# A change to a kernel

A Trainium2 kernel in Tile. Each change is traced through the code before it is run; then its result is given, and at the end why.

## The inputs

From the reference program:

~~~python
kernel_name = 'mk_seq_preln_d1_jaxref_r4_43890f'
_drawn_inputs = setup_inputs
def setup_inputs(seed: int=0):
    np.random.seed(seed)
    _w = jnp.asarray
    def _L0_attn_setup():
        import jax, jax.numpy as jnp
        import numpy as np
        HEADS = 32
        key = jax.random.key(seed)
        ks = jax.random.split(key, 5)
        H = 1024
        B, S = (2, 512)
        w_scale = 1.0 / np.sqrt(H)
        return {'x': jax.random.normal(ks[0], (B, S, H), dtype=jnp.float32), 'attn_qkvw': jax.random.normal(ks[1], (H, 3 * H), dtype=jnp.float32) * w_scale, 'attn_qkvb': jax.random.normal(ks[2], (3 * H,), dtype=jnp.float32) * 0.02, 'attn_ow': jax.random.normal(ks[3], (H, H), dtype=jnp.float32) * w_scale, 'attn_ob': jax.random.normal(ks[4], (H,), dtype=jnp.float32) * 0.02}
    _L0_attn_in = _L0_attn_setup()
    def _L0_ffn_setup():
        import jax, jax.numpy as jnp
        import numpy as np
        D = 1024
        F = 2752
        B, S = (4, 512)
        key = jax.random.key(seed)
        k_x, k_g, k_u, k_d = jax.random.split(key, 4)
        scale = 0.02
        return {'x': jax.random.normal(k_x, (B, S, D), dtype=jnp.float32), 'W_gate': jax.random.normal(k_g, (F, D), dtype=jnp.float32) * scale, 'W_up': jax.random.normal(k_u, (F, D), dtype=jnp.float32) * scale, 'W_down': jax.random.normal(k_d, (D, F), dtype=jnp.float32) * scale}
    _L0_ffn_in = _L0_ffn_setup()
    _d = {'L0_attn_x': _L0_attn_in['x'], 'L0_attn_attn_qkvw': _L0_attn_in['attn_qkvw'], 'L0_attn_attn_qkvb': _L0_attn_in['attn_qkvb'], 'L0_attn_attn_ow': _L0_attn_in['attn_ow'], 'L0_attn_attn_ob': _L0_attn_in['attn_ob'], 'L0_ffn_W_gate': _L0_ffn_in['W_gate'], 'L0_ffn_W_up': _L0_ffn_in['W_up'], 'L0_ffn_W_down': _L0_ffn_in['W_down']}
    _x0 = _d['L0_attn_x']
    _d['L0_attn_x'] = jax.random.normal(jax.random.fold_in(jax.random.key(seed), 1), (2, 1024, 1024), dtype=_x0.dtype)
    del _x0
    return _d
def setup_inputs(seed=0):
    import zlib
    import numpy as np
    out = dict(_drawn_inputs(seed))
    spreads = {}
    factors = {'L0_attn_attn_qkvb': 2.756, 'L0_attn_attn_ob': 2.815}
    for name, (base, spread) in spreads.items():
        noise = np.random.default_rng([zlib.crc32(name.encode()), seed]).standard_normal(out[name].shape)
        drawn = base * np.exp(spread * noise) if base else spread * noise
        out[name] = jnp.asarray(drawn.astype(out[name].dtype))
    for name, factor in factors.items():
        out[name] = (out[name] * factor).astype(out[name].dtype)
    return out
~~~

## The kernel

This version passes the check below. Lines that stand in the diff are not repeated here, as marked.

~~~python
import math
from contextlib import ExitStack
import concourse.bass as bass
import concourse.tile as tile
from concourse import mybir
from concourse._compat import with_exitstack
from concourse.masks import make_identity
F32 = mybir.dt.float32
F32R = mybir.dt.float32r
AF = mybir.ActivationFunctionType
ALU = mybir.AluOpType
AX = mybir.AxisListType
P = 128
HEADS = 32
HD = 32
NH = 512
EPS = 1e-5
PART = 4
DRAM = bass.MemoryType.DRAM
class Steps:
    def __init__(self):
# ... lines 22 to 49 stand in the diff
    tc: tile.TileContext,
    x: bass.AP,
    w_qk: bass.AP,
    w_v: bass.AP,
    b_qk: bass.AP,
    b_v: bass.AP,
    w_o: bass.AP,
    b_o: bass.AP,
    w_gu: bass.AP,
    w_gu_tail: bass.AP,
    w_dn: bass.AP,
    out: bass.AP,
):
    nc = tc.nc
    B, S, H = x.shape
    G = w_qk.shape[0]
# ... lines 66 to 71 stand in the diff
    FT = F - NFULL * P
    assert 2 * FT == P
# ... lines 74 to 80 stand in the diff
    dram = ctx.enter_context(tc.tile_pool(name="dram", bufs=1, space=DRAM))
    psum = ctx.enter_context(tc.tile_pool(name="psum", bufs=1, space=bass.MemoryType.PSUM))
    def ltile(shape, tag, bufs, name, dt=F32):
        return lin.tile(shape, dt, tag=tag, bufs=bufs, name=name)
    def T(name):
# ... lines 86 to 97 stand in the diff
        return const.tile(shape, F32, tag=tag, bufs=bufs, name=name)
    ident = const.tile([P, P], F32, tag="ident", name="ident")
    make_identity(nc, ident)
# ... lines 101 to 128 stand in the diff
        sd = small([P, 1], "sd", 3, f"sd_{name}")
# ... lines 130 to 151 stand in the diff
            nc.sync.dma_start(tiles[t], x[b, t * P : (t + 1) * P, :])
        def norm(t):
# ... lines 154 to 176 stand in the diff
            ps = st[w, s]
            nc.tensor.matmul(
                ps, wqk[b, g][:, w, kc, :], xnT[b, s][:, kc, :], start=(kc == 0), stop=(kc == KC - 1)
            )
            if kc < KC - 1:
                return
            bias = bqk_t[:, w * G + g : w * G + g + 1]
            full = Sm(f"qf_{b}_{g}_{w}_{s}")
            if w == 0:
                nc.vector.tensor_scalar(full, ps, bias, SCALE, ALU.add, ALU.mult)
            else:
                nc.scalar.activation(full, ps, AF.Identity, bias=bias, scale=1.0)
            hi = Sm(f"hi_{b}_{g}_{w}_{s}", F32R)
# ... lines 190 to 199 stand in the diff
                    last = w == 1 and s == NS - 1 and kc == KC - 1
# ... lines 201 to 221 stand in the diff
            nc.tensor.matmul(
                st["ps"],
                xnT[b, t // TB][:, kc, (t % TB) * P : (t % TB + 1) * P],
                st["w"][kc // 4][:, kc % 4, :],
                start=(kc == 0),
                stop=(kc == KC - 1),
            )
            if kc < KC - 1:
# ... lines 230 to 246 stand in the diff
            nc.gpsimd.memset(t[:, kt, :, 1, :], 1.0)
# ... lines 248 to 286 stand in the diff
                nc.tensor.matmul(
                    ps[:, s * NH : (s + 1) * NH],
                    self.q[i][:, qt * P : (qt + 1) * P],
                    self.k[i][:, s * NH : (s + 1) * NH],
                    start=True,
                    stop=True,
                )
            c = i * NT + qt
            nc.vector.tensor_reduce(self.nm[:, c : c + 1], ps, AX.X, ALU.max, negate=True)
        def spread(self):
# ... lines 297 to 309 stand in the diff
                nc.tensor.matmul(
                    ps[:, s * NH : (s + 1) * NH],
                    self.k[i][:, kt * P : (kt + 1) * P],
                    self.q[i][:, s * NH : (s + 1) * NH],
# ... lines 314 to 361 stand in the diff
            nxt = pairs[k + 1] if k + 1 < len(pairs) else None
            rows = []
# ... lines 364 to 478 stand in the diff
            if kc == 0:
                st["ps", which] = lps(f"pg_{b}_{blk}_{c}_{which}")
            ps = st["ps", which]
            nc.tensor.matmul(
                ps, w[:, which, kc, :], st["xT"][:, kc, :], start=(kc == 0), stop=(kc == KC - 1)
            )
            if kc < KC - 1:
                return
            if which == 0:
                sg = Sm(f"sg_{b}_{blk}_{c}")
                if tail:
                    nc.scalar.activation(sg[FT:], ps[:FT], AF.Silu)
# ... lines 491 to 516 stand in the diff
            if ci == 0:
                st["pd"] = lps(f"pd_{b}_{blk}_{pi}_{hf}_{t}")
            r = slice(FT, P) if c == NFULL else slice(0, P)
# ... lines 520 to 539 stand in the diff
        for c in chunks:
            if c % PART == 0:
                q.add(lambda pi=c // PART: alloc_h(pi))
# ... lines 543 to 602 stand in the diff
    from concourse.bass_utils import run_bass_kernel_spmd
    x = np.ascontiguousarray(inputs["L0_attn_x"])
    qkvw = np.asarray(inputs["L0_attn_attn_qkvw"])
    qkvb = np.asarray(inputs["L0_attn_attn_qkvb"])
    ow = np.asarray(inputs["L0_attn_attn_ow"])
    ob = np.ascontiguousarray(inputs["L0_attn_attn_ob"])
    wg = np.asarray(inputs["L0_ffn_W_gate"])
    wu = np.asarray(inputs["L0_ffn_W_up"])
    wd = np.asarray(inputs["L0_ffn_W_down"])
    H = x.shape[-1]
    F = wg.shape[0]
    G = KC = H // P
    NF = F // P
    gu = np.stack([wg, wu])
    arrays = {
        "in_x": x,
        "in_w_qk": np.ascontiguousarray(
            qkvw[:, : 2 * H].reshape(KC, P, 2, G, P).transpose(3, 1, 2, 0, 4)
        ),
        "in_w_v": np.ascontiguousarray(
            qkvw[:, 2 * H :].reshape(KC, P, H).transpose(1, 0, 2)
        ),
        "in_b_qk": np.ascontiguousarray(qkvb[: 2 * H].reshape(2 * G, P).T),
        "in_b_v": np.ascontiguousarray(qkvb[2 * H :]),
        "in_w_o": np.ascontiguousarray(ow.reshape(KC, P, H).transpose(1, 0, 2)),
        "in_b_o": ob,
        "in_w_gu": np.ascontiguousarray(
            gu[:, : NF * P].reshape(2, NF, P, KC, P).transpose(1, 4, 0, 3, 2)
        ),
        "in_w_gu_tail": np.ascontiguousarray(
            gu[:, NF * P :].reshape(2, F - NF * P, KC, P).transpose(3, 2, 0, 1)
        ).reshape(P, KC, 2 * (F - NF * P)),
        "in_w_dn": np.ascontiguousarray(wd.T),
    }
    nc = bacc.Bacc("TRN2", target_bir_lowering=False, num_devices=1, dynamic_dma_scratch_size=1024)
    args = [
        nc.dram_tensor(name, a.shape, mybir.dt.from_np(a.dtype), kind="ExternalInput").ap()
        for name, a in arrays.items()
    ]
    args.append(nc.dram_tensor("out_0", x.shape, F32, kind="ExternalOutput").ap())
    with tile.TileContext(nc) as tc:
        preln_block_kernel(tc, *args)
    r = run_bass_kernel_spmd(nc, [arrays], core_ids=[0])
    return r.results[0]["out_0"]
~~~

## The check

Each version is built for the chip and then run in the instruction-level simulator with its race detector on. The run must end, and the outputs must be finite and agree with the reference within bounds. A version can fail by a data race, a semaphore race, a deadlock, NaN or inf, wrong values, a read of memory that it has not written, or a refusal by the build. The simulator fills memory that was never written with NaN and refuses most reads of bytes that still belong to an earlier tile. Tile gives a tile its slot at its first write; tiles of one tag take their slots in the order in which the code first writes them, while other ready work may be reordered; a deadlock over slots is found when the kernel is built. The race detector takes semaphore waits and drains, with what follows from them, as order. Queue order serves between TensorE's matmuls and transposes, except in the row-tile case below; on another engine it does not order a compute instruction's write after an earlier compute instruction's read, whatever the distance. It also counts as data races, when nothing orders them, two engines on one PSUM bank and 32-partition quadrant, reads included; two matmuls from different row tiles of one tiling mode into one bank and quadrant; and two Pool instructions in which different Q7 cores both read or both write the same 16 partitions, the cores being counted from each operand's start partition. A wait on an engine's compute instruction covers its earlier compute instructions. Most reads of SBUF or PSUM bytes last written under another tensor's name are refused, padding included.

## Change 1, to the kernel above

~~~diff
--- before.py
+++ after.py
@@ -22,28 +22,59 @@
         self.items = []
     def add(self, fn, cost=0.0, needs=None, gives=None):
         self.items.append((fn, cost, needs, gives))
+    def slack(self, cost):
+        self.items.append((lambda: None, cost, None, None))
     @property
     def cost(self):
         return sum(i[1] for i in self.items)
-def interleave(done, *queues):
-    at = [0] * len(queues)
-    spent = [0.0] * len(queues)
-    total = [max(q.cost, 1e-9) for q in queues]
-    while True:
-        left = [i for i, q in enumerate(queues) if at[i] < len(q.items)]
-        if not left:
-            return
-        for i in sorted(left, key=lambda i: spent[i] / total[i]):
-            fn, cost, needs, gives = queues[i].items[at[i]]
-            if needs is None or needs in done:
-                fn()
-                at[i] += 1
-                spent[i] += cost
-                if gives is not None:
-                    done.add(gives)
-                break
-        else:
-            raise RuntimeError("the steps wait for each other")
+class Emitter:
+    def __init__(self):
+        self.done = set()
+        self.clock = 0.0
+        self.put_off = []
+    def later(self, delay, fn, gives=None):
+        self.put_off.append((self.clock + delay, len(self.put_off), fn, gives))
+    def settle(self, everything=False):
+        while True:
+            due = [p for p in self.put_off if p is not None and (everything or p[0] <= self.clock)]
+            if not due:
+                return
+            first = min(due, key=lambda p: p[:2])
+            self.put_off[self.put_off.index(first)] = None
+            first[2]()
+            if first[3] is not None:
+                self.done.add(first[3])
+    def run(self, *queues, side=()):
+        spent = {id(q): 0.0 for q in (*side, *queues)}
+        total = {id(q): max(q.cost, 1e-9) for q in (*side, *queues)}
+        while any(q.items for q in queues):
+            left = [q for q in (*side, *queues) if q.items]
+            for q in sorted(left, key=lambda q: spent[id(q)] / total[id(q)]):
+                fn, cost, needs, gives = q.items[0]
+                if needs is None or needs in self.done:
+                    q.items.pop(0)
+                    fn()
+                    spent[id(q)] += cost
+                    self.clock += cost
+                    if gives is not None:
+                        self.done.add(gives)
+                    self.settle()
+                    break
+            else:
+                waiting = [p for p in self.put_off if p is not None]
+                assert waiting, ("the steps wait for each other", [q.items[0][2] for q in left])
+                self.clock = min(p[0] for p in waiting)
+                self.settle()
+class Stream:
+    def __init__(self, bufs):
+        self.bufs, self.loads, self.at = bufs, [], 0
+    def next(self):
+        if self.at < len(self.loads):
+            self.at += 1
+            self.loads[self.at - 1]()
+    def begin(self):
+        for _ in range(self.bufs):
+            self.next()
 @with_exitstack
 def preln_block_kernel(
     ctx: ExitStack,
@@ -66,6 +97,7 @@
     KC = H // P
     NT = S // P
     NS = S // NH
+    NHF = H // NH
     TB = NH // P
     NFULL = w_gu.shape[0]
     F = w_dn.shape[0]
@@ -74,7 +106,8 @@
     HPG = P // HD
     PAIRS = HEADS // 2
     SCALE = 1.0 / math.sqrt(HD)
-    MM4, MM1 = 853.0, 213.0
+    MM4, MM1 = 855.0, 230.0
+    QTR = 4
     const = ctx.enter_context(tc.tile_pool(name="const", bufs=1))
     lin = ctx.enter_context(tc.tile_pool(name="lin", bufs=1))
     att = ctx.enter_context(tc.tile_pool(name="att", bufs=1))
@@ -86,12 +119,16 @@
         return ltile([P, KC, NH], "T", 2, name)
     def D(name):
         return ltile([P, 4, NH], "D", 3, name)
+    def Hs(name):
+        return ltile([P, 4, NH], "H", 2, name)
     def W(name):
         return ltile([P, 2, KC, P], "W", 2, name)
     def X(name):
         return ltile([P, H], "X", 6, name)
     def Sm(name, dt=F32):
         return ltile([P, NH], "S" if dt == F32 else "Sr", 3, name, dt)
+    def Pt(name):
+        return att.tile([P, S], F32, tag="p", bufs=8, name=name)
     def lps(name, shape=(P, NH)):
         return psum.tile(list(shape), F32, tag="lin", bufs=2, name=name)
     def small(shape, tag, bufs, name):
@@ -101,28 +138,24 @@
     eps_t = const.tile([P, 1], F32, tag="eps", name="eps_t")
     nc.vector.memset(eps_t, EPS)
     bqk_t = const.tile([P, 2 * G], F32, tag="bqk", name="bqk_t")
-    nc.sync.dma_start(bqk_t, b_qk)
-    bo_t = const.tile([P, H], F32, tag="bo", name="bo_t")
-    nc.sync.dma_start(bo_t, b_o.partition_broadcast(P))
+    def dtile(shape, name):
+        return dram.tile(shape, F32, tag=name, name=name)
     dq = {
-        (b, g, w, hl): dram.tile([P, S], F32, tag=f"dq{b}_{g}_{w}_{hl}", name=f"dq{b}_{g}_{w}_{hl}")
+        (b, g, w): dtile([P, 4, S], f"dq{b}_{g}_{w}")
         for b in range(B)
         for g in range(G)
         for w in range(2)
-        for hl in range(2)
     }
-    dv = {
-        (b, hf): dram.tile([S, NH], F32, tag=f"dv{b}_{hf}", name=f"dv{b}_{hf}")
-        for b in range(B)
-        for hf in range(H // NH)
-    }
-    dctx = [dram.tile([H, S], F32, tag=f"dctx{b}", name=f"dctx{b}") for b in range(B)]
-    dsum = [dram.tile([HEADS, S], F32, tag=f"dsum{b}", name=f"dsum{b}") for b in range(B)]
-    drec = [dram.tile([HEADS, S], F32, tag=f"drec{b}", name=f"drec{b}") for b in range(B)]
-    done = set()
-    def layernorm(src, dst, name):
-        st = small([P, H // NH, nc.vector.BN_STATS_DIM], "st", 3, f"st_{name}")
-        for i in range(H // NH):
+    dv = {(b, hf): dtile([S, NH], f"dv{b}_{hf}") for b in range(B) for hf in range(NHF)}
+    dctx = {(b, i): dtile([H // QTR, S], f"dctx{b}_{i}") for b in range(B) for i in range(QTR)}
+    dsum = {(b, i): dtile([HEADS // QTR, S], f"dsum{b}_{i}") for b in range(B) for i in range(QTR)}
+    drec = {(b, i): dtile([HEADS // QTR, S], f"drec{b}_{i}") for b in range(B) for i in range(QTR)}
+    em = Emitter()
+    wst = Stream(2)
+    dst = Stream(3)
+    def layernorm(src, dst_, name):
+        st = small([P, NHF, nc.vector.BN_STATS_DIM], "st", 3, f"st_{name}")
+        for i in range(NHF):
             nc.vector.bn_stats(st[:, i, :], src[:, i * NH : (i + 1) * NH])
         mv = small([P, nc.vector.BN_AGGR_DIM], "mv", 3, f"mv_{name}")
         nc.vector.bn_aggr(mv, st.rearrange("p a b -> p (a b)"))
@@ -130,22 +163,22 @@
         nc.scalar.activation(sd, mv[:, 1:2], AF.Sqrt, bias=eps_t, scale=1.0)
         rstd = small([P, 1], "rstd", 3, f"rstd_{name}")
         nc.vector.reciprocal(rstd, sd)
-        nc.vector.tensor_scalar(dst, src, mv[:, 0:1], rstd, ALU.subtract, ALU.mult)
+        nc.vector.tensor_scalar(dst_, src, mv[:, 0:1], rstd, ALU.subtract, ALU.mult)
     def transpose_steps(q, dstT, src, t, name):
         def go(hf):
             pt = lps(f"pt_{name}_{hf}", (P, 4, P))
             for i in range(4):
                 kc = hf * 4 + i
                 nc.tensor.transpose(pt[:, i, :], src()[:, kc * P : (kc + 1) * P], ident)
-            dst = dstT()[:, hf * 4 : hf * 4 + 4, t * P : (t + 1) * P]
+            d = dstT()[:, hf * 4 : hf * 4 + 4, t * P : (t + 1) * P]
             if hf % 2 == 0:
-                nc.vector.tensor_copy(dst, pt)
+                nc.vector.tensor_copy(d, pt)
             else:
-                nc.scalar.copy(dst, pt)
+                nc.scalar.copy(d, pt)
         for hf in range(KC // 4):
-            q.add(lambda hf=hf: go(hf), 600.0)
+            q.add(lambda hf=hf: go(hf), 860.0)
     xnT = {}
-    def ln1_steps(q, b):
+    def ln1(b):
         tiles = {}
         def load(t):
             tiles[t] = X(f"x_{b}_{t}")
@@ -154,23 +187,27 @@
             layernorm(tiles[t], tiles[t], f"a{b}_{t}")
         def alloc(s):
             xnT[b, s] = T(f"xnT_{b}_{s}")
-        for t in range(NT + 3):
-            if t < NT:
-                q.add(lambda t=t: load(t))
-            if 0 <= t - 2 < NT:
-                q.add(lambda t=t - 2: norm(t))
-            if 0 <= t - 3 < NT:
-                u = t - 3
-                if u % TB == 0:
-                    q.add(lambda s=u // TB: alloc(s))
-                transpose_steps(
-                    q, lambda s=u // TB: xnT[b, s], lambda u=u: tiles[u], u % TB, f"a{b}_{u}"
-                )
+        def turn(q, u):
+            if u % TB == 0:
+                q.add(lambda: alloc(u // TB))
+            transpose_steps(
+                q, lambda: xnT[b, u // TB], lambda: tiles[u], u % TB, f"a{b}_{u}"
+            )
+        return load, norm, turn
     wqk = {}
-    def load_wqk(b, g):
-        wqk[b, g] = W(f"wqk_{b}_{g}")
-        nc.sync.dma_start(wqk[b, g], w_qk[g])
-    def qk_steps(q, b, g, load_next):
+    def plan_wqk(b, g):
+        def load():
+            wqk[b, g] = W(f"wqk_{b}_{g}")
+            nc.sync.dma_start(wqk[b, g], w_qk[g])
+        wst.loads.append(load)
+    def qk_steps(q, b, g):
+        plan_wqk(b, g)
+        def store(w, s, hl, part):
+            rows = dq[b, g, w][:, :, s * NH : (s + 1) * NH].rearrange("p (a c) n -> p a c n", a=2)
+            rows = rows[:, hl, :, :] if w == 0 else rows[:, :, hl, :]
+            src = part.bitcast(F32)
+            dup = bass.AP(src.tensor, src.offset, [src.ap[0], [0, 2], src.ap[1]])
+            nc.sync.dma_start(rows, dup)
         def project(w, s, kc, st={}):
             if kc == 0:
                 st[w, s] = lps(f"pq_{b}_{g}_{w}_{s}")
@@ -190,10 +227,11 @@
             nc.gpsimd.tensor_copy(hi, full)
             lo = Sm(f"lo_{b}_{g}_{w}_{s}", F32R)
             nc.gpsimd.tensor_tensor(lo, full, hi.bitcast(F32), ALU.subtract)
-            for hl, part in ((0, hi), (1, lo)):
-                nc.sync.dma_start(
-                    dq[b, g, w, hl][:, s * NH : (s + 1) * NH], part.bitcast(F32)
-                )
+            last = w == 1 and s == NS - 1
+            em.later(4000.0, lambda: store(w, s, 0, hi))
+            em.later(5500.0, lambda: store(w, s, 1, lo), ("qk", b, g) if last else None)
+            if last:
+                wst.next()
         for w in range(2):
             for s in range(NS):
                 for kc in range(KC):
@@ -201,21 +239,21 @@
                     q.add(
                         lambda w=w, s=s, kc=kc: project(w, s, kc),
                         MM4,
-                        gives=("qk", b, g) if last else None,
+                        gives=("proj", b, g) if last else None,
                     )
-        if load_next is not None:
-            q.add(load_next)
     def v_steps(q, b, hf):
-        st = {}
-        def load():
-            cols = slice(hf * NH, (hf + 1) * NH)
-            st["w"] = []
-            for i in range(KC // 4):
-                w = D(f"wv_{b}_{hf}_{i}")
-                nc.sync.dma_start(w, w_v[:, 4 * i : 4 * i + 4, cols])
-                st["w"].append(w)
-            st["b"] = Sm(f"bv_{b}_{hf}")
+        st = {"w": {}}
+        cols = slice(hf * NH, (hf + 1) * NH)
+        def load_w(i):
+            st["w"][i] = D(f"wv_{b}_{hf}_{i}")
+            nc.sync.dma_start(st["w"][i], w_v[:, 4 * i : 4 * i + 4, cols])
+        for i in range(KC // 4):
+            dst.loads.append(lambda i=i: load_w(i))
+        def load_b():
+            st["b"] = small([P, NH], "bv", 1, f"bv_{b}_{hf}")
             nc.sync.dma_start(st["b"], b_v[cols].partition_broadcast(P))
+        def store(t, vv):
+            nc.sync.dma_start(dv[b, hf][t * P : (t + 1) * P, :], vv)
         def project(t, kc):
             if kc == 0:
                 st["ps"] = lps(f"pvv_{b}_{hf}_{t}")
@@ -230,17 +268,17 @@
                 return
             vv = Sm(f"vv_{b}_{hf}_{t}")
             nc.vector.tensor_tensor(vv, st["ps"], st["b"], ALU.add)
-            nc.sync.dma_start(dv[b, hf][t * P : (t + 1) * P, :], vv)
-        q.add(load)
+            last = t == NT - 1
+            em.later(3000.0, lambda: store(t, vv), ("v", b, hf) if last else None)
+            if last:
+                for _ in range(KC // 4):
+                    dst.next()
+        q.add(load_b)
         for t in range(NT):
             for kc in range(KC):
-                last = t == NT - 1 and kc == KC - 1
-                q.add(
-                    lambda t=t, kc=kc: project(t, kc), MM4, gives=("v", b, hf) if last else None
-                )
-    vt = {}
+                q.add(lambda t=t, kc=kc: project(t, kc), MM4)
     vones = [
-        const.tile([P, NT, HPG, 2, HD], F32, tag=f"vones{i}", name=f"vones{i}") for i in range(2)
+        const.tile([P, NT, 2, 2, HD], F32, tag=f"vones{i}", name=f"vones{i}") for i in range(2)
     ]
     for t in vones:
         for kt in range(NT):
@@ -248,39 +286,27 @@
     class Pair:
         def __init__(self, b, n):
             self.b, self.n, self.g = b, n, (2 * n) // HPG
-            self.hf = self.g // (G // 2)
+            self.hf = self.g // (G // NHF)
             self.name = f"{b}_{n}"
-        def load(self):
-            b, g = self.b, self.g
-            self.q, self.k = [], []
+            self.v = vones[(b * PAIRS + n) % 2]
+            self.q, self.k, self.m, self.p = [], [], [None, None], {}
+        def load(self, i):
+            r = ((2 * self.n + i) % HPG) * HD
+            for w, tag, to in ((0, "qs", self.q), (1, "ks", self.k)):
+                t = att.tile([P, S], F32R, tag=tag, bufs=4, name=f"{tag}_{self.name}_{i}")
+                src = dq[self.b, self.g, w][r : r + HD, :, :].rearrange("d c n -> (d c) n")
+                nc.sync.dma_start(t.bitcast(F32), src)
+                to.append(t)
+        def load_v(self):
             for i in range(2):
-                r = ((2 * self.n + i) % HPG) * HD
-                for w, order, tag, to in ((0, (0, 0, 1, 1), "qs", self.q), (1, (0, 1, 0, 1), "ks", self.k)):
-                    t = att.tile([P, S], F32R, tag=tag, bufs=4, name=f"{tag}_{self.name}_{i}")
-                    for blk, hl in enumerate(order):
-                        nc.sync.dma_start(
-                            t[blk * HD : (blk + 1) * HD, :].bitcast(F32),
-                            dq[b, g, w, hl][r : r + HD, :],
-                        )
-                    to.append(t)
-        def load_v(self):
-            b, g = self.b, self.g
-            if (b, g) in vt:
-                return
-            t = vones[(b * G + g) % 2]
-            c = (g % (G // 2)) * P
-            for j in range(HPG):
+                c = ((2 * self.n + i) * HD) % NH
                 nc.sync.dma_start(
-                    t[:, :, j, 0, :],
-                    dv[b, self.hf][:, c + j * HD : c + (j + 1) * HD].rearrange(
-                        "(c p) n -> p c n", p=P
-                    ),
+                    self.v[:, :, i, 0, :],
+                    dv[self.b, self.hf][:, c : c + HD].rearrange("(c p) n -> p c n", p=P),
                 )
-            vt[b, g] = t
         def start(self):
             self.nm = small([P, HD], "nm", 2, f"nm_{self.name}")
             nc.gpsimd.memset(self.nm, 0.0)
-            self.p = {}
         def rows(self, i, qt):
             ps = psum.tile([P, S], F32, tag="s", bufs=2, name=f"s_{self.name}_{i}_{qt}")
             for s in range(NS):
@@ -297,13 +323,15 @@
             nmT = small([P, HD], "nmT", 2, f"nmT_{self.name}")
             nc.vector.transpose(nmT, self.nm)
             dm = dram.tile([HD, P], F32, tag="dm", bufs=3, name=f"dm_{self.name}")
-            nc.sync.dma_start(dm.rearrange("i (a c) -> a i c", c=HD), nmT)
-            self.m = []
-            for i in range(2):
-                m = att.tile([P, S], F32, tag="m", bufs=4, name=f"m_{self.name}_{i}")
+            def store():
+                nc.sync.dma_start(dm.rearrange("i (a c) -> a i c", c=HD), nmT)
+            def load(i):
+                self.m[i] = att.tile([P, S], F32, tag="m", bufs=4, name=f"m_{self.name}_{i}")
                 src = dm[i * NT : (i + 1) * NT, :].rearrange("i c -> (i c)")
-                nc.sync.dma_start(m, src.partition_broadcast(P))
-                self.m.append(m)
+                nc.sync.dma_start(self.m[i], src.partition_broadcast(P))
+            em.later(3000.0, store)
+            em.later(6500.0, lambda: load(0))
+            em.later(6600.0, lambda: load(1), ("max", self.b, self.n))
         def columns(self, i, kt):
             ps = psum.tile([P, S], F32, tag="s", bufs=2, name=f"t_{self.name}_{i}_{kt}")
             for s in range(NS):
@@ -314,48 +342,49 @@
                     start=True,
                     stop=True,
                 )
-            p = att.tile([P, S], F32, tag="p", bufs=5, name=f"p_{self.name}_{i}_{kt}")
+            p = Pt(f"p_{self.name}_{i}_{kt}")
             nc.vector.tensor_tensor(p, ps, self.m[i], ALU.add)
             nc.scalar.activation(p, p, AF.Exp)
             self.p[i, kt] = p
-        def values(self, kt, s):
-            if kt == 0 and s == 0:
+        def values(self, kt):
+            if kt == 0:
                 self.acc = psum.tile([P, NS, NH], F32, tag="acc", bufs=1, name=f"acc_{self.name}")
-            v = vt[self.b, self.g]
-            for i in range(2):
-                j = (2 * self.n + i) % HPG
-                lhsT = v[:, kt, j, :, :].rearrange("p a n -> p (a n)")
-                nc.tensor.matmul(
-                    self.acc[i * 2 * HD : (i + 1) * 2 * HD, s, :],
-                    lhsT,
-                    self.p[i, kt][:, s * NH : (s + 1) * NH],
-                    start=(kt == 0),
-                    stop=(kt == NT - 1),
-                )
+            for s in range(NS):
+                for i in range(2):
+                    nc.tensor.matmul(
+                        self.acc[i * 2 * HD : (i + 1) * 2 * HD, s, :],
+                        self.v[:, kt, i, :, :].rearrange("p a n -> p (a n)"),
+                        self.p[i, kt][:, s * NH : (s + 1) * NH],
+                        start=(kt == 0),
+                        stop=(kt == NT - 1),
+                    )
         def finish(self):
             cs = att.tile([P, S], F32, tag="cs", bufs=1, name=f"cs_{self.name}")
             nc.scalar.copy(cs, self.acc.rearrange("p a b -> p (a b)"))
-            for i in range(2):
-                h, r = 2 * self.n + i, 2 * i * HD
-                nc.sync.dma_start(dctx[self.b][h * HD : (h + 1) * HD, :], cs[r : r + HD, :])
-                nc.sync.dma_start(dsum[self.b][h : h + 1, :], cs[r + HD : r + HD + 1, :])
+            part, n = divmod(self.n, PAIRS // QTR)
+            def store(i):
+                h, r = 2 * n + i, 2 * i * HD
+                nc.sync.dma_start(dctx[self.b, part][h * HD : (h + 1) * HD, :], cs[r : r + HD, :])
+                nc.sync.dma_start(dsum[self.b, part][h : h + 1, :], cs[r + HD : r + HD + 1, :])
+            em.later(2500.0, lambda: store(0))
+            em.later(2600.0, lambda: store(1), ("ctx", self.b, self.n))
     def attention_steps():
         pairs = [Pair(b, n) for b in range(B) for n in range(PAIRS)]
         queues = []
+        RUN = 2
+        def prep(q, p):
+            q.add(lambda: p.load(0), needs=("qk", p.b, p.g))
+            q.add(lambda: p.load(1))
+            q.add(p.start)
         def row_steps(p):
-            out_ = []
-            for i in range(2):
-                for qt in range(NT):
-                    out_.append((lambda i=i, qt=qt: p.rows(i, qt), 2 * MM1))
-            return out_
-        def prep(q, p):
-            q.add(p.load, needs=("qk", p.b, p.g))
-            q.add(p.start)
+            return [(i, qt) for i in range(2) for qt in range(NT)]
         first = Steps()
         prep(first, pairs[0])
-        for fn, cost in row_steps(pairs[0]):
-            first.add(fn, cost)
+        first.add(pairs[0].load_v, needs=("v", 0, 0))
+        for i, qt in row_steps(pairs[0]):
+            first.add(lambda i=i, qt=qt: pairs[0].rows(i, qt), 2 * MM1)
         first.add(pairs[0].spread)
+        first.slack(9000.0)
         queues.append(first)
         for k, p in enumerate(pairs):
             q = Steps()
@@ -364,115 +393,164 @@
             if nxt is not None:
                 prep(q, nxt)
                 rows = row_steps(nxt)
-            q.add(p.load_v, needs=("v", p.b, p.hf))
             cols = [(kt, i) for kt in range(NT) for i in range(2)]
-            vals = []
+            ready, spread = [], False
             for c, (kt, i) in enumerate(cols):
+                if c == 4 and nxt is not None:
+                    q.add(nxt.load_v, needs=("v", nxt.b, nxt.hf))
                 for _ in range(2 if c > 1 else 0):
                     if rows:
-                        fn, cost = rows.pop(0)
-                        q.add(fn, cost)
+                        j, qt = rows.pop(0)
+                        q.add(lambda p=nxt, j=j, qt=qt: p.rows(j, qt), 2 * MM1)
                         if not rows:
-                            q.add(nxt.spread)
-                q.add(lambda p=p, i=i, kt=kt: p.columns(i, kt), 2 * MM1)
-                if c >= 3:
-                    vkt, vs = divmod(c - 3, 2)
-                    q.add(lambda p=p, a=vkt, s=vs: p.values(a, s), 2 * MM4 / 2)
-            for c in range(len(cols) - 3, len(cols)):
-                vkt, vs = divmod(c, 2)
-                q.add(lambda p=p, a=vkt, s=vs: p.values(a, s), 2 * MM4 / 2)
-            q.add(p.finish, gives=("ctx", p.b, p.n))
+                            spread = True
+                q.add(
+                    lambda p=p, i=i, kt=kt: p.columns(i, kt),
+                    2 * MM1,
+                    needs=("max", p.b, p.n) if c == 0 else None,
+                )
+                if spread and c >= 10:
+                    q.add(nxt.spread)
+                    spread = False
+                if i == 1:
+                    ready.append(kt)
+                if i == 0 and len(ready) == RUN:
+                    for v in ready:
+                        q.add(lambda p=p, v=v: p.values(v), 2 * MM4)
+                    ready = []
+            q.slack(1500.0)
+            for v in ready:
+                q.add(lambda p=p, v=v: p.values(v), 2 * MM4)
+            q.add(p.finish)
             queues.append(q)
         return queues
-    def recip_steps(q, b):
-        def go():
-            cols = HEADS * S // P
-            sm = small([P, cols], "sums", 1, f"sums_{b}")
+    ctxT = {}
+    def prep_ctx(b):
+        q = Steps()
+        def recip(i):
+            cols = HEADS // QTR * S // P
+            sm = small([P, cols], "sums", 2, f"sums_{b}_{i}")
             flat = lambda d: d.rearrange("h s -> (h s)").rearrange("(p c) -> p c", p=P)
-            nc.sync.dma_start(sm, flat(dsum[b]))
-            rc = small([P, cols], "recs", 1, f"recs_{b}")
-            nc.vector.reciprocal(rc, sm)
-            nc.sync.dma_start(flat(drec[b]), rc)
-        q.add(go, needs=("ctx", b, PAIRS - 1))
+            nc.sync.dma_start(sm, flat(dsum[b, i]))
+            rc = small([P, cols], "recs", 2, f"recs_{b}_{i}")
+            def go():
+                nc.vector.reciprocal(rc, sm)
+                nc.sync.dma_start(flat(drec[b, i]), rc)
+            em.later(4000.0, go, ("rec", b, i))
+        def alloc(blk):
+            ctxT[b, blk] = T(f"ctx_{b}_{blk}")
+        def load(blk, i):
+            cols = slice(blk * NH, (blk + 1) * NH)
+            n = KC // QTR
+            part = ctxT[b, blk][:, i * n : (i + 1) * n, :]
+            nc.sync.dma_start(part, dctx[b, i][:, cols].rearrange("(g p) n -> p g n", p=P))
+            rec = Pt(f"rec_{b}_{blk}_{i}").rearrange("p (g n) -> p g n", g=n)
+            for j in range(HPG):
+                src = drec[b, i][:, cols].rearrange("(g j) n -> j g n", j=HPG)
+                nc.sync.dma_start(
+                    rec[j * HD : (j + 1) * HD, :, :], src[j].partition_broadcast(HD)
+                )
+            nc.gpsimd.tensor_tensor(part, part, rec, ALU.mult)
+        per = PAIRS // QTR
+        for i in range(QTR):
+            q.add(lambda i=i: recip(i), needs=("ctx", b, (i + 1) * per - 1))
+            if i == 0:
+                q.add(lambda: alloc(0), needs=("proj", B - 1, G - 1) if b == 0 else ("oproj", b - 1, NS - 1))
+            q.add(lambda i=i: load(0, i), needs=("rec", b, i), gives=("prep", b, 0, i))
+        for blk in range(1, NS):
+            q.add(lambda blk=blk: alloc(blk), needs=("oproj", b, blk - 1))
+            for i in range(QTR):
+                q.add(lambda blk=blk, i=i: load(blk, i), gives=("prep", b, blk, i))
+        return q
     def oproj_steps(q, b, blk, st):
-        c0 = blk * NH
-        def load():
-            st["c"] = T(f"ctx_{b}_{blk}")
-            nc.sync.dma_start(
-                st["c"], dctx[b][:, c0 : c0 + NH].rearrange("(g p) n -> p g n", p=P)
-            )
-            for i in range(2):
-                r = D(f"rec_{b}_{blk}_{i}")
-                for j in range(HPG):
-                    src = drec[b][:, c0 : c0 + NH].rearrange("(g j) n -> j g n", j=HPG)
-                    nc.sync.dma_start(
-                        r[j * HD : (j + 1) * HD, :, :],
-                        src[j, i * 4 : i * 4 + 4, :].partition_broadcast(HD),
-                    )
-                part = st["c"][:, i * 4 : i * 4 + 4, :]
-                nc.gpsimd.tensor_tensor(part, part, r, ALU.mult)
+        st["w"] = {}
+        def load_w(hf, i):
+            st["w"][hf, i] = D(f"wo_{b}_{blk}_{hf}_{i}")
+            nc.sync.dma_start(st["w"][hf, i], w_o[:, 4 * i : 4 * i + 4, hf * NH : (hf + 1) * NH])
+        for hf in range(NHF):
+            for i in range(KC // 4):
+                dst.loads.append(lambda hf=hf, i=i: load_w(hf, i))
+        def load_b(hf):
+            st["bo", hf] = Sm(f"bo_{b}_{blk}_{hf}")
+            nc.sync.dma_start(st["bo", hf], b_o[hf * NH : (hf + 1) * NH].partition_broadcast(P))
         def load_x(t):
             u = blk * TB + t
             st["x", t] = X(f"x1_{b}_{u}")
             nc.sync.dma_start(st["x", t], x[b, u * P : (u + 1) * P, :])
-            nc.gpsimd.tensor_tensor(st["x", t], st["x", t], bo_t, ALU.add)
-        def load_w(hf):
-            st["w"] = []
-            for i in range(KC // 4):
-                w = D(f"wo_{b}_{blk}_{hf}_{i}")
-                nc.sync.dma_start(w, w_o[:, 4 * i : 4 * i + 4, hf * NH : (hf + 1) * NH])
-                st["w"].append(w)
+            for hf in range(NHF):
+                xs = st["x", t][:, hf * NH : (hf + 1) * NH]
+                nc.gpsimd.tensor_tensor(xs, xs, st["bo", hf], ALU.add)
         def project(hf, t, g):
             if g == 0:
                 st["ps"] = lps(f"po_{b}_{blk}_{hf}_{t}")
             nc.tensor.matmul(
                 st["ps"],
-                st["c"][:, g, t * P : (t + 1) * P],
-                st["w"][g // 4][:, g % 4, :],
+                ctxT[b, blk][:, g, t * P : (t + 1) * P],
+                st["w"][hf, g // 4][:, g % 4, :],
                 start=(g == 0),
                 stop=(g == G - 1),
             )
             if g == G - 1:
                 xs = st["x", t][:, hf * NH : (hf + 1) * NH]
                 nc.vector.tensor_tensor(xs, st["ps"], xs, ALU.add)
-        def norm(t):
-            st["n", t] = X(f"xn2_{b}_{blk}_{t}")
-            layernorm(st["x", t], st["n", t], f"f{b}_{blk}_{t}")
+                if t == TB - 1:
+                    for _ in range(KC // 4):
+                        dst.next()
         def alloc():
             st["xT"] = T(f"xn2T_{b}_{blk}")
-        q.add(load)
+        def turn(t):
+            transpose_steps(q, lambda: st["xT"], lambda: st["n", t], t, f"f{b}_{blk}_{t}")
+        for hf in range(NHF):
+            q.add(lambda hf=hf: load_b(hf))
         for t in range(TB):
             q.add(lambda t=t: load_x(t))
-        for hf in range(H // NH):
-            q.add(lambda hf=hf: load_w(hf))
+        q.slack(6000.0)
+        n = KC // QTR
+        for hf in range(NHF):
             for t in range(TB):
                 for g in range(G):
-                    q.add(lambda hf=hf, t=t, g=g: project(hf, t, g), MM4)
-                if hf == 1 and t > 0:
+                    needs = ("prep", b, blk, g // n) if hf == 0 and t == 0 and g % n == 0 else None
+                    q.add(lambda hf=hf, t=t, g=g: project(hf, t, g), MM4, needs=needs)
+                if hf == NHF - 1:
+                    q.add(lambda t=t: norm2(b, blk, t, st))
                     if t == 1:
                         q.add(alloc)
-                    q.add(lambda t=t - 1: norm(t))
-                    if t > 1:
-                        transpose_steps(
-                            q, lambda: st["xT"], lambda t=t - 2: st["n", t], t - 2, f"f{b}_{blk}_{t - 2}"
-                        )
-        transpose_steps(
-            q, lambda: st["xT"], lambda: st["n", TB - 2], TB - 2, f"f{b}_{blk}_{TB - 2}"
-        )
-        q.add(lambda: norm(TB - 1))
-        transpose_steps(
-            q, lambda: st["xT"], lambda: st["n", TB - 1], TB - 1, f"f{b}_{blk}_{TB - 1}"
-        )
+                    if t > 0:
+                        turn(t - 1)
+        q.add(lambda: None, gives=("oproj", b, blk))
+        q.slack(6000.0)
+        turn(TB - 1)
+        q.slack(1500.0)
+    def norm2(b, blk, t, st):
+        st["n", t] = X(f"xn2_{b}_{blk}_{t}")
+        layernorm(st["x", t], st["n", t], f"f{b}_{blk}_{t}")
     chunks = list(range(NFULL + 1))
     parts = [chunks[i : i + PART] for i in range(0, len(chunks), PART)]
-    def load_gu(st, b, blk, c):
-        w = W(f"gu_{b}_{blk}_{c}")
-        if c < NFULL:
-            nc.sync.dma_start(w, w_gu[c])
-        else:
-            nc.sync.dma_start(w[:, 0, :, :], w_gu_tail)
-        st["gu", c] = w
     def ffn_steps(q, b, blk, st):
+        def load_gu(c):
+            w = W(f"gu_{b}_{blk}_{c}")
+            if c < NFULL:
+                nc.sync.dma_start(w, w_gu[c])
+            else:
+                nc.sync.dma_start(w[:, 0, :, :], w_gu_tail)
+            st["gu", c] = w
+        def load_d(pi, hf):
+            part = parts[pi]
+            w = D(f"wd_{b}_{blk}_{pi}_{hf}")
+            r0 = part[0] * P
+            cols = slice(hf * NH, (hf + 1) * NH)
+            nf = min(len(part), NFULL - part[0])
+            nc.sync.dma_start(
+                w[:, :nf, :], w_dn[r0 : r0 + nf * P, cols].rearrange("(c p) n -> p c n", p=P)
+            )
+            if nf < len(part):
+                nc.sync.dma_start(w[FT:, nf, :], w_dn[r0 + nf * P : F, cols])
+            st["wd", pi, hf] = w
+        for c in chunks:
+            wst.loads.append(lambda c=c: load_gu(c))
+        for pi in range(len(parts)):
+            for hf in range(NHF):
+                dst.loads.append(lambda pi=pi, hf=hf: load_d(pi, hf))
         def gate_up(c, which, kc):
             tail = c == NFULL
             w = st["gu", c]
@@ -491,26 +569,18 @@
                 else:
                     nc.scalar.activation(sg, ps, AF.Silu)
                 st["sg"] = sg
+            h = st["h", c // PART]
             if which == 1:
-                h = st["h", c // PART]
                 nc.vector.tensor_tensor(h[:, c % PART, :], ps, st["sg"], ALU.mult)
+                wst.next()
             elif tail:
-                h = st["h", c // PART]
                 nc.vector.tensor_tensor(h[FT:, c % PART, :], ps[FT:], st["sg"][FT:], ALU.mult)
+                wst.next()
         def alloc_h(pi):
-            st["h", pi] = ltile([P, PART, NH], "H", 2, f"h_{b}_{blk}_{pi}")
-        def load_d(pi, hf):
-            part = parts[pi]
-            w = D(f"wd_{b}_{blk}_{pi}_{hf}")
-            r0 = part[0] * P
-            cols = slice(hf * NH, (hf + 1) * NH)
-            nf = min(len(part), NFULL - part[0])
-            nc.sync.dma_start(
-                w[:, :nf, :], w_dn[r0 : r0 + nf * P, cols].rearrange("(c p) n -> p c n", p=P)
-            )
-            if nf < len(part):
-                nc.sync.dma_start(w[FT:, nf, :], w_dn[r0 + nf * P : F, cols])
-            st["wd", hf] = w
+            st["h", pi] = Hs(f"h_{b}_{blk}_{pi}")
+        def store(t):
+            u = blk * TB + t
+            nc.sync.dma_start(out[b, u * P : (u + 1) * P, :], st["x", t])
         def down(pi, hf, t, ci):
             part = parts[pi]
             c = part[ci]
@@ -520,20 +590,19 @@
             nc.tensor.matmul(
                 st["pd"],
                 st["h", pi][r, ci, t * P : (t + 1) * P],
-                st["wd", hf][r, ci, :],
+                st["wd", pi, hf][r, ci, :],
                 start=(ci == 0),
                 stop=(ci == len(part) - 1),
             )
             if ci == len(part) - 1:
                 xs = st["x", t][:, hf * NH : (hf + 1) * NH]
                 nc.vector.tensor_tensor(xs, st["pd"], xs, ALU.add)
-                if pi == len(parts) - 1 and hf == 1:
-                    u = blk * TB + t
-                    nc.sync.dma_start(out[b, u * P : (u + 1) * P, :], st["x", t])
+                if pi == len(parts) - 1 and hf == NHF - 1:
+                    em.later(1500.0, lambda: store(t))
+                if t == TB - 1:
+                    dst.next()
         def down_steps(pi):
-            for hf in range(H // NH):
-                q.add(lambda hf=hf: load_d(pi, hf))
-            for hf in range(H // NH):
+            for hf in range(NHF):
                 for t in range(TB):
                     for ci in range(len(parts[pi])):
                         q.add(lambda hf=hf, t=t, ci=ci: down(pi, hf, t, ci), MM4)
@@ -543,60 +612,75 @@
             for which in range(2 if c < NFULL else 1):
                 for kc in range(KC):
                     q.add(lambda c=c, w=which, kc=kc: gate_up(c, w, kc), MM4)
-            if c + 2 in chunks:
-                q.add(lambda c=c + 2: load_gu(st, b, blk, c))
             if c % PART == 0 and c > 0:
                 down_steps(c // PART - 1)
+        q.slack(4000.0)
         down_steps(len(parts) - 1)
-    def tail_steps(q, b):
-        recip_steps(q, b)
-        for blk in range(NS):
-            st = {}
-            q.add(lambda st=st, blk=blk: (load_gu(st, b, blk, 0), load_gu(st, b, blk, 1)))
-            oproj_steps(q, b, blk, st)
-            ffn_steps(q, b, blk, st)
+    def joined(qs):
+        out_ = Steps()
+        for k in qs:
+            out_.items.extend(k.items)
+        return out_
     with tc.manual_schedule():
-        head = Steps()
-        head.add(lambda: load_wqk(0, 0))
-        ln1_steps(head, 0)
-        head.add(lambda: load_wqk(0, 1))
-        qk_steps(head, 0, 0, None)
-        interleave(done, head)
-        fill = Steps()
-        def group_steps(b, gs):
-            for g in gs:
-                if (b, g) == (0, 0):
-                    continue
-                nb, ng = (b, g + 1) if g + 1 < G else (b + 1, 0)
-                nxt = (lambda nb=nb, ng=ng: load_wqk(nb, ng)) if nb < B else None
-                qk_steps(fill, b, g, nxt)
+        head, fill, keep_qk = Steps(), Steps(), Steps()
+        load, norm, turn = ln1(0)
+        for t in range(4):
+            head.add(lambda t=t: load(t))
+        head.add(lambda: (nc.sync.dma_start(bqk_t, b_qk), wst.begin()))
+        for t in range(NT):
+            if t == 0:
+                head.add(lambda: norm(0))
+            if t + 1 < NT:
+                head.add(lambda t=t + 1: norm(t))
+            turn(head, t)
+            if t + 4 < NT:
+                head.add(lambda t=t + 4: load(t))
+        head.add(dst.begin)
+        qk_steps(head, 0, 0)
         v_steps(fill, 0, 0)
-        group_steps(0, range(0, G // 2))
+        for g in range(1, G // 2):
+            qk_steps(fill, 0, g)
         v_steps(fill, 0, 1)
-        group_steps(0, range(G // 2, G))
-        ln1_steps(fill, 1)
+        load1, norm1, turn1 = ln1(1)
+        for g in range(G // 2, G):
+            qk_steps(fill, 0, g)
+            if g == G - 2:
+                for t in range(4):
+                    fill.add(lambda t=t: load1(t))
+        for t in range(NT):
+            if t == 0:
+                fill.add(lambda: norm1(0))
+                fill.add(lambda: norm1(1))
+                fill.slack(5000.0)
+            if t + 2 < NT:
+                fill.add(lambda t=t + 2: norm1(t))
+            turn1(fill, t)
+            if t + 4 < NT:
+                fill.add(lambda t=t + 4: load1(t))
         v_steps(fill, 1, 0)
-        group_steps(1, range(0, G // 2))
+        for g in range(0, G // 2):
+            qk_steps(fill, 1, g)
         v_steps(fill, 1, 1)
-        group_steps(1, range(G // 2, G))
+        for g in range(G // 2, G):
+            qk_steps(fill if g < G - 1 else keep_qk, 1, g)
+        def tail(q, b):
+            for blk in range(NS):
+                st = {}
+                oproj_steps(q, b, blk, st)
+                ffn_steps(q, b, blk, st)
+        ffn0, ffn1, keep = Steps(), Steps(), Steps()
+        tail(ffn0, 0)
+        while keep.cost < 30 * MM4:
+            keep.items.insert(0, ffn0.items.pop())
+        tail(ffn1, 1)
         queues = attention_steps()
-        def joined(qs):
-            out_ = Steps()
-            for k in qs:
-                out_.items.extend(k.items)
-            return out_
-        interleave(done, joined(queues[: PAIRS + 2]), fill)
-        ffn0 = Steps()
-        tail_steps(ffn0, 0)
-        keep = Steps()
-        spare = 30 * MM4
-        while keep.cost < spare:
-            keep.items.insert(0, ffn0.items.pop())
-        interleave(done, joined(queues[PAIRS + 2 :]), ffn0)
-        ffn1 = Steps()
-        tail_steps(ffn1, 1)
-        interleave(done, keep)
-        interleave(done, ffn1)
+        em.run(head)
+        em.run(joined(queues[: PAIRS + 1]), fill)
+        prep0, prep1 = prep_ctx(0), prep_ctx(1)
+        em.run(joined(queues[PAIRS + 1 :]), joined([keep_qk, ffn0]), side=(prep0, prep1))
+        em.run(keep, side=(prep1,))
+        em.run(ffn1, side=(prep1,))
+        em.settle(True)
 def kernel(**inputs):
     import numpy as np
     import concourse.bacc as bacc
~~~

### Trace

1. The diff in order.
 - `Steps.slack`, `Emitter`, `Stream` replace `interleave`: the order of emission, delayed emission, and prefetch.
 - Constants, `NHF`, `QTR`. Tag "H" gets a helper, and tag "p" goes from 5 to 8 buffers.
 - `bo_t` is removed. `dq` becomes [128,4,1024]; `dctx`, `dsum` and `drec` are cut in quarters.
 - `ln1` gives load/norm/turn. `qk_steps` stores later, through a step-0 source. `v_steps` streams weights; "bv" is a tag of 1.
 - `vones` becomes per pair. `Pair.load`, `load_v`, `spread`, `values` and `finish` change, with delayed DMAs.
 - `attention_steps` reorders; `prep_ctx` is new; `oproj_steps` and `ffn_steps` stream their weights; the driver is rewritten.

2. Emitter. A step runs when `needs in self.done`; `settle` emits what is due. If every queue head is blocked, the clock jumps to the earliest delayed item. Can no item be waiting? The needs are "qk", "v", "max", "ctx", "rec", "prep", "proj", "oproj". Fill has no needs, so it gives "qk" and "v" for all of b=0 and for b=1 up to g=6. `keep_qk` gives ("qk",1,7) and ("proj",1,7), and stands ahead of `ffn0`. prep0 needs ("ctx",0,15), which pair 15's `finish`, in the first run, puts off by 2600; prep1 needs ("oproj",0,1) from `ffn0`. No cycle appears. `em.settle(True)` emits the last stores.

3. Tag W, 2 slots. `wst.begin()` loads wqk(0,0) and wqk(0,1), after all plans are built. Each group calls `wst.next()` after its last matmul, and each FFN chunk once: at `which == 1`, or in the tail branch. The third load therefore takes a slot whose last reader is already emitted. The plan order (0,0)…(1,7), then 22 chunks per block, is the use order.

4. Tag D, 3 slots. Begin loads wv00_0, wv00_1, wv01_0. The end of v(0,0) calls next twice, with both wv00 tiles read out: wv01_1, wv10_0. The end of v(1,1) leaves wo 00, 01, 10 (half, index) loaded. Half 0 of oproj adds wo 11 and wd(0,0); half 1 adds wd(0,1) and wd(1,0). Each (pi,hf) then adds one. The last of 6 parts holds chunks 20 and 21, nf=1, so its rows 64..127 at index 1 are written and read through `r = slice(FT, P)`. Closed.

5. Tags S and Sr, 3 slots each. Can a new `hi`/`lo` want a slot whose store is not emitted? A projection ends at T, its stores are due at T+4000 and T+5500, and the next ends no sooner than T+8*855 = T+6840. Both are out by then. `vv` is due at T+3000. Two `bo` tiles are live until `load_x(3)`, whose steps follow with zero cost in that queue; nothing else in tag S is taken meanwhile.

6. dq layout. "p (a c) n" with a=2: for w=0, `rows[:, hl]` puts hi at 0,1 and lo at 2,3. For w=1, `rows[:, :, hl]` puts hi at 0,2 and lo at 1,3. The load "(d c) n" makes partition 4d+c for q and k alike, so the contraction is hi·hi+hi·lo+lo·hi+lo·lo, as before. The source `[src.ap[0], [0, 2], src.ap[1]]` is 128×2×512 and keeps dim 0 as the partition step; the Trainium skill allows a DMA source to repeat. Its tensor comes from `part.bitcast(F32)`, so no cast is meant; how that handle carries its dtype is not printed.

7. Is every part of dq written before `load`? ("qk",b,g) comes with the low store of w=1, s=1. All earlier stores have earlier due times, and `settle` takes them in order.

8. vones: [128,8,2,2,32]; the memset still covers `[:, kt, :, 1, :]`. Pair k+1's load goes out at c=4 of pair k, into the tile of pair k-1, whose values are all emitted. Column ((2n+i)*32)%512 and hf=g//4 agree; pair 0 loads under ("v",0,0).

9. qs/ks: 2 tiles per pair, 4 slots, pairs k and k+1. m: 4 slots, first written in `load(i)` at 6500 and 6600 after spread. Rows run at c=2..9 and spread at c=10; `columns` at c=0 waits for ("max",…). Every column of pair k is emitted before pair k+2 writes m. nmT has a slot in hand.

10. Tag p. Columns (0,0),(0,1),(1,0),(1,1),(2,0) give 5 tiles, then values 0 and 1 free 4. A middle trip again peaks at 5; after (7,1), 6 and 7 remain, 4 tiles. `rec` adds one, read by the multiply in the same step. 8 suffices. `acc` uses 2 banks, halves i in separate quadrants, each with its own start. `cs` is stored within 2600, far ahead of the next finish.

11. Tag T, 2 slots. ctx_0_0 waits for ("proj",1,7), when no reader of xnT_1 is left to emit. xn2T_0_0 takes the other. ctx_0_1 waits for ("oproj",0,0); xn2T_0_1 follows the FFN that reads xn2T_0_0. ctx_1_0 waits for ("oproj",0,1). Each finds a slot.

12. Tag X, 6 slots: four x1 and two xn2. norm2(2) follows turn(0); norm2(3) follows turn(1). At a block's end the last four downs fall at T0, +1710, +3420, +5130, so the store of t=3 is due at T0+6630 while the next `load_x` steps come from T0+5985. Does one of them need that slot? Four new tiles need four slots: two from xn2, and those of t=0 and t=1, stored by T0+3210. t=2 is out too. This takes slots from a free pool; strict rotation would already block xn2_2 on the live x1_0 in the earlier version, so rotation is ruled out.

13. Quarter tensors. dctx [256,1024] as "(g p) n" gives g=2, matching `part` and `rec` [128,2,512]. Head g*4+j is row g*128+j*32. dsum 8×1024 is 128×64. Recip i waits for the last of its 4 pairs, and earlier ctx stores precede it. The Pool multiply has all operands at partition 0, in SBUF.

14. Space per partition. lin: 32768+24576+16384+16384+24576+6144+6144 = 126976. att: 16384+16384+16384+32768+4096 = 86016. const: ident 512, eps 32, bqk 64, vones 8192, bv 2048, nm and nmT 512, sums and recs 1024, norm smalls 480, total 12864. The sum is 225856, against a little under 229376-1024 = 228352 if the scratch takes 1024. The earlier version sums to 224832. It fits by about 2,300. PSUM stays 2+4+2 banks.

15. Weighing. No tile is written before its slot's last reader is emitted, and no read precedes its writer. The riskiest new access is the step-0 source of the dq store, with its hand-built AP; `src = part.bitcast(F32)` and the intact first dim close it as far as printed. Next come the narrow space margin and the pending X store, closed by the counts in steps 14 and 12. The forecast is a pass.

Verdict before the run: it passes the check (chance of passing: 83 in 100).

### Result

The version passed the check. It also gave the right result on a Trainium2 chip.

## Why change 1 passed

A near version deadlocked:

~~~text
DeadlockException: Deadlock detected!
Tile nm_1_4_6784 (needed by I-6785, InstMemset from kernel.py::309) is waiting for a slot of tag 'nm' of pool 'const' (bufs=2); all of that tag's slots are held by nm_1_2_6045, nm_1_3_6445.
Tile xn2_0_0_2_6156 (needed by I-6166, InstTensorScalarPtr from kernel.py::166) is waiting for a slot of tag 'X' of pool 'lin' (bufs=6); all of that tag's slots are held by x1_0_0_5807, x1_0_1_5811, x1_0_2_5815, x1_0_3_5819, xn2_0_0_0_6055, xn2_0_0_1_6114.
Tile t_1_1_1_2_6193 (needed by I-6194, InstMatmult from kernel.py::338) is waiting for a slot of tag 's' of pool 'psum' (bufs=2); all of that tag's slots are held by s_1_2_0_6_6177, s_1_2_0_7_6183.
[cut]
~~~

From that version to this one (the hunks that bear on the fault; 6 others are left out):

~~~diff
--- before.py
+++ after.py
@@ -501,4 +497,8 @@
                     for _ in range(KC // 4):
                         dst.next()
+        def alloc():
+            st["xT"] = T(f"xn2T_{b}_{blk}")
+        def turn(t):
+            transpose_steps(q, lambda: st["xT"], lambda: st["n", t], t, f"f{b}_{blk}_{t}")
         for hf in range(NHF):
             q.add(lambda hf=hf: load_b(hf))
@@ -514,14 +514,15 @@
                 if hf == NHF - 1:
                     q.add(lambda t=t: norm2(b, blk, t, st))
+                    if t == 1:
+                        q.add(alloc)
+                    if t > 0:
+                        turn(t - 1)
         q.add(lambda: None, gives=("oproj", b, blk))
+        q.slack(6000.0)
+        turn(TB - 1)
+        q.slack(1500.0)
     def norm2(b, blk, t, st):
         st["n", t] = X(f"xn2_{b}_{blk}_{t}")
         layernorm(st["x", t], st["n", t], f"f{b}_{blk}_{t}")
-    def turn_steps(q, b, blk, st):
-        def alloc():
-            st["xT"] = T(f"xn2T_{b}_{blk}")
-        q.add(alloc, gives=("T", b + 1, 0) if blk == NS - 1 else None)
-        for t in range(TB):
-            transpose_steps(q, lambda: st["xT"], lambda t=t: st["n", t], t, f"f{b}_{blk}_{t}")
     chunks = list(range(NFULL + 1))
     parts = [chunks[i : i + PART] for i in range(0, len(chunks), PART)]
@@ -665,23 +664,14 @@
         for g in range(G // 2, G):
             qk_steps(fill if g < G - 1 else keep_qk, 1, g)
-        keep_qk.add(lambda: None, gives=("T", 0, 0))
-        keep_qk.add(lambda: None, gives=("T", 0, 1))
-        def tail(q, b, both):
-            sts = [{} for _ in range(NS)]
-            if both:
-                oproj_steps(q, b, 0, sts[0], X)
-                oproj_steps(q, b, 1, sts[1], Pt)
+        def tail(q, b):
             for blk in range(NS):
-                if not both:
-                    oproj_steps(q, b, blk, sts[blk], X)
-                    q.slack(6000.0)
-                turn_steps(q, b, blk, sts[blk])
-                q.slack(1500.0)
-                ffn_steps(q, b, blk, sts[blk])
+                st = {}
+                oproj_steps(q, b, blk, st)
+                ffn_steps(q, b, blk, st)
         ffn0, ffn1, keep = Steps(), Steps(), Steps()
-        tail(ffn0, 0, False)
+        tail(ffn0, 0)
         while keep.cost < 30 * MM4:
             keep.items.insert(0, ffn0.items.pop())
-        tail(ffn1, 1, False)
+        tail(ffn1, 1)
         queues = attention_steps()
         em.run(head)
~~~

The tightest place is tag X with 6 slots. After `load_x`, four slots hold x1 tiles, which live through the FFN as residual and output. The four `norm2` tiles share the other two.

In this version `turn(t - 1)` stands inside the projection loop. The order is norm2(0), norm2(1), turn(0), norm2(2), turn(1), norm2(3). The transposes that last read xn2 tile 0 are thus written before xn2 tile 2 is first written, and those of tile 1 before tile 3.

The near version ran all four `norm2` steps in `oproj_steps` and all transposes afterwards in `turn_steps`. Its message shows this state: `xn2_0_0_2_6156` wants a slot while x1 tiles 0 to 3, `xn2_0_0_0_6055` and `xn2_0_0_1_6114` hold all six. The readers that would free the last two came behind the blocked step. The waits on tags `nm` and `s` likely follow from that block; the message is cut.

The deciding rule comes from the Tile behaviour and the message: a tile takes its slot at its first write, tiles of one tag are first written in code order, a slot frees only after its tile's last access (here a read), and under `tc.manual_schedule()` an instruction that has to wait holds up everything written after it on its engine. The near version's `dq` layout is not named by the message. The new one runs correctly in the simulator and on the chip.

The trace in hindsight. The forecast was right. Step 12 decided it: "norm2(2) follows turn(0); norm2(3) follows turn(1)" is exactly the order that the near version lacked.

Step 2 is false in one detail: "Fill has no needs, so it gives "qk" and "v" for all of b=0". ("qk",0,0) comes from `qk_steps(head, 0, 0)`; fill gives groups 1 to 7 of b=0. No conclusion depends on it.

Step 14 recounts to 225856 bytes, and 224832 for the earlier version. Its limit rested on a guess that the scratch takes 1024; the build shows that the version fits. Step 6 left open how `part.bitcast(F32)` carries its dtype through the hand-built AP; the simulator and chip results settle that for this kernel.

To carry over. When steps under `tc.manual_schedule()` are regrouped around a shared tag, count the long-lived tiles first, then check that the last access of each short-lived tile is emitted before the first write that needs its slot. Here four residual tiles left two of six slots, so the transposes had to alternate with the norms.
